# A change to a kernel

A Trainium2 kernel in raw Bass. Each change is traced through the code before it is run; then its result is given, and at the end why.

## The inputs

From the reference program:

~~~python
kernel_name = 'mk_conv_attn_hybrid_d4_conv_nchw256_r2_224a0c'
~~~

The reference program's inputs, by name, type and shape:

~~~text
x: float32 [4, 128, 32, 32]
L0_conv_theta_w: float32 [64, 128]
L0_conv_theta_b: float32 [64]
L0_conv_phi_w: float32 [64, 128]
L0_conv_phi_b: float32 [64]
L0_conv_g_w: float32 [64, 128]
L0_conv_g_b: float32 [64]
L0_conv_w_w: float32 [128, 64]
L0_conv_w_b: float32 [128]
L0_conv_gamma: float32 [128]
L0_conv_beta: float32 [128]
L1_conv_experts: float32 [8, 128, 128, 3, 3]
L1_conv_w_r1: float32 [128, 32]
L1_conv_b_r1: float32 [32]
L1_conv_w_r2: float32 [32, 8]
L1_conv_b_r2: float32 [8]
L1_conv_w_f1: float32 [16, 32]
L1_conv_b_f1: float32 [32]
L1_conv_w_f2: float32 [32, 1]
L1_conv_b_f2: float32 [1]
L2_attn_W_attn: float32 [128, 384]
L2_attn_W_proj: float32 [128, 128]
L2_ffn_attention_mask: float32 [8, 1, 1, 2048]
L2_ffn_wr: float32 [128, 1]
L2_ffn_br: float32 [1]
L2_ffn_w1: float32 [128, 512]
L2_ffn_b1: float32 [512]
L2_ffn_w2: float32 [512, 128]
L2_ffn_b2: float32 [128]
L3_attn_Wcq: float32 [128, 48]
L3_attn_q_norm_w: float32 [48]
L3_attn_Wq_nope: float32 [48, 512]
L3_attn_Wq_rope: float32 [48, 512]
L3_attn_Wckv: float32 [128, 32]
L3_attn_kv_norm_w: float32 [32]
L3_attn_Wk_nope: float32 [32, 512]
L3_attn_Wv: float32 [32, 512]
L3_attn_Wk_rope: float32 [128, 32]
L3_attn_W_imp: float32 [128, 1]
L3_attn_Wsel_k: float32 [128, 1024]
L3_attn_Wsel_v: float32 [128, 512]
L3_attn_Wwin_k: float32 [128, 1024]
L3_attn_Wwin_v: float32 [128, 512]
L3_attn_Wgate: float32 [128, 3]
L3_attn_Wproj: float32 [512, 128]
L3_ffn_gate_w: float32 [128, 8]
L3_ffn_gate_b: float32 [8]
L3_ffn_w1: float32 [8, 128, 512]
L3_ffn_b1: float32 [8, 512]
L3_ffn_w2: float32 [8, 512, 128]
L3_ffn_b2: float32 [8, 128]
~~~

## The kernel

This version passes the check below. Parts that the changes do not touch are left out, as marked.

~~~python
import itertools
import math
import numpy as np
import concourse.bass as bass
from concourse import mybir
from contextlib import ExitStack
F32 = mybir.dt.float32
F32R = mybir.dt.float32r
BF16 = mybir.dt.bfloat16
U32 = mybir.dt.uint32
ALU = mybir.AluOpType
ACT = mybir.ActivationFunctionType
AX = mybir.AxisListType
B, C, HW, N = 4, 128, 32, 1024
NT = N // 128
TT = B * NT
HALF = 512
# ... lines 18 to 50 left out
def stage_conv(nc, keep, P, T, ident, lohi, below, tri, identb, both, d):
    with ExitStack() as ctx:
# ... lines 53 to 125 left out
        with nc.Block() as block:
# ... lines 127 to 136 left out
            def _(act):
# ... lines 138 to 148 left out
                for b in range(B):
                    act.wait_ge(we_ready, b + 1)
                    nc.scalar.activation(WE[:, b, :], P[4][:, 0:C], ACT.Copy).then_inc(we_copied, 1)
# ... lines 152 to 160 left out
                for b in range(B):
                    act.wait_ge(padded, b + 1)
                    nc.scalar.activation(XPH[:, b, :, :], XP[:, b, :, :], ACT.Copy).then_inc(image_high, 1)
# ... lines 164 to 168 left out
                nc.scalar.activation(fq[:, :], P[2][0:LOW, :], ACT.Copy).then_inc(fq_copied, 1)
# ... lines 170 to 178 left out
                def keep_turned(b):
                    for u in range(2 * b, 2 * b + 2):
                        act.wait_ge(t_ready, u + 1)
                        nc.scalar.activation(T[:, 4 * u:4 * u + 4, :], P[4 + u % 2][:, :].rearrange("p (t c) -> p t c", t=4),
                                             ACT.Copy).then_inc(t_copied, 1)
                for k, (b, n) in enumerate(jobs):
# ... lines 185 to 187 left out
                    nc.scalar.activation(part(KDH, b, n), part(KD, b, n), ACT.Copy).then_inc(kernel_high, 1)
# ... lines 189 to 204 left out
            def _(pe):
# ... lines 206 to 298 left out
                def turn(b):
# ... lines 300 to 327 left out
            def _(dve):
# ... lines 329 to 386 left out
                nc.vector.tensor_tensor(sc[:, 3:4], vec[:, 2:3], sc[:, 1:2], ALU.subtract).then_inc(gn_stats, 1)
# ... lines 388 to 403 left out
                nc.vector.tensor_scalar(gmv[:, :, 0], gg[:, :, 0], sc[:, 3:4], None, ALU.subtract).then_inc(gvar, 1)
# ... lines 405 to 407 left out
                for b in range(B):
                    nc.vector.tensor_scalar(XP[:, b, 1:1 + HW, 1:1 + HW],
                                            X[:, b * N:(b + 1) * N].rearrange("p (h w) -> p h w", h=HW),
                                            gmv[:, b, 0:1], gq[:, b:b + 1], ALU.subtract, ALU.mult).then_inc(padded, 1)
# ... lines 412 to 426 left out
                nc.vector.tensor_tensor(lg[:, :, :], lg[:, :, :], lm[:, :, None].broadcast_to([C, B, E1]),
                                        ALU.subtract).then_inc(lsub, 1)
# ... lines 429 to 485 left out
def norm_scalar(nc, act, s, b, P, XC, ln):
    act.wait_ge(s["ln_var"], b + 1)
    nc.scalar.activation(ln["sd"][:, :], ln["va"][:, :], ACT.Sqrt).then_inc(s["ln_std"], 1)
    for h in range(2):
        act.wait_ge(s["xt_ready"], b * 2 + h + 1)
        nc.scalar.activation(XC[:, h * HALF:(h + 1) * HALF], P[h], ACT.Copy).then_inc(s["xc_ready"], 1)
# ... lines 492 to 505 left out
HEADS_AT = 96
# ... lines 507 to 550 left out
class Course:
    def __init__(self):
# ... lines 553 to 555 left out
        self.tiles.sort(key=lambda t: (t[0], t[1]))
        self.first = [[t[0] for t in self.tiles].index(p) for p in pairs]
        self.final = [f + 2 * p + 1 for p, f in enumerate(self.first)]
        self.adds = []
        for p in pairs:
            f = self.first[p]
            for k in range(f + 1, self.final[p] + 1):
                q0, w = self.tiles[k][2:4]
# ... lines 564 to 581 left out
        self.bank = {st: n % 3 for n, st in enumerate(jobs)}
# ... lines 583 to 591 left out
def stage_attn2(nc, keep, PS, P, T, ident, identb, masks, turned, d, rows_in):
    with ExitStack() as ctx:
# ... lines 594 to 601 left out
        KS = [sb("KS%d" % x, [128, H2, N], F32R) for x in range(2)]
# ... lines 603 to 607 left out
        RT, RQ, RL = sb("RT", [128, PAIR2]), sb("RQ", [128, 2, PAIR2 // 32]), sb("RL", [128, 2, PAIR2])
        YT = sb("YT", [128, 2, PAIR2])
        ones, zero = sb("ones", [128, D2]), sb("zero", [128, 1])
# ... lines 611 to 615 left out
        ring = lambda st: P[course.bank[st]]
        turning = lambda st: P[course.turn_bank[st]]
        COPIES = 12 * 16
        def after(eng, *events):
            values = {}
            for name, st in filter(None, events):
                values[name] = max(count[name][st], values.get(name, 0))
            for name, value in values.items():
                eng.wait_ge(s[name], value)
# ... lines 625 to 632 left out
        with nc.Block() as block:
# ... lines 634 to 638 left out
                    after(sp, ("reduced", ("qk", b, w, 1)), b > 1 and ("scored", ("score", b - 2, len(tiles) - 1, 0)))
# ... lines 640 to 650 left out
            def _(pool):
                def add(b, n):
                    p, q0, w, one, other = course.adds[n]
# ... lines 654 to 663 left out
                nc.gpsimd.memset(zero[:, :], 0.0).then_inc(s["ready"], 1)
                pool.wait_ge(s["ready"], 4)
                for x in range(2):
                    pool.dma_start(KS[x][HEADS_AT:HEADS_AT + H2, :, :], d["head_rows"]).then_inc(rows_in, 16)
# ... lines 668 to 671 left out
            def _(pe):
                def keep_clock():
                    for _ in range(40):
                        nc.tensor.matmul(P[7][:, 0:384], identb[:, :], masks.rearrange("p a n -> p (a n)"), start=True, stop=True)
# ... lines 676 to 694 left out
                def far_scores(st):
# ... lines 696 to 701 left out
                    bank, diagonal, rows = ring(st), c0 + w == (i + 1) * 128, slice(0, HEADS_AT)
# ... lines 703 to 717 left out
                def key_major(st):
                    _, b, k, part = st
                    p, c, q0, w, masked = tiles[k]
                    old = course.before_in_turn[st]
                    after(pe, old and ("taken", old), k == course.first[p] and part == 0 and ("taken", ("turn", b, p)))
                    each, whole, rows = HALF // w, masked and w == 128, slice(0, HEADS_AT + H2)
# ... lines 724 to 733 left out
                def values(st):
                    _, b, k = st
                    p, c, q0, w, _ = tiles[k]
# ... lines 737 to 744 left out
                    last.then_inc(s["weighed"], 1)
                def denominators(st):
# ... lines 747 to 751 left out
                    last.then_inc(s["summed"], 1)
# ... lines 753 to 789 left out
            def _(act):
# ... lines 791 to 793 left out
                def keep_tokens(st):
# ... lines 795 to 797 left out
                    nc.scalar.activation(XC[:, half * HALF:(half + 1) * HALF], ring(st), ACT.Copy).then_inc(s["copied"], 1)
                def round_product(st):
# ... lines 800 to 803 left out
                    nc.scalar.activation(HI[:, w, half * HALF:(half + 1) * HALF], ring(st), ACT.Copy).then_inc(s["copied"], 1)
                def keep_values(st):
                    _, b, half = st
                    after(act, ("filled", st), b > 1 and ("weighed", ("value", b - 2, len(tiles) - 1)))
                    nc.scalar.activation(V[:, b % 2, 4 * half:4 * half + 4, :].rearrange("p t c -> p (t c)"), ring(st), ACT.Copy)\
                        .then_inc(s["copied"], 1)
# ... lines 810 to 838 left out
            def _(dve):
# ... lines 840 to 865 left out
                def low_part(st):
# ... lines 867 to 869 left out
                    nc.vector.tensor_tensor(LO[:, w, cols], ring(st), HI[:, w, cols].bitcast(F32), ALU.subtract)\
                        .then_inc(s["reduced"], 1)
                def far_maxima(st):
# ... lines 873 to 878 left out
                    nc.vector.tensor_reduce(out, ring(st)[:, 0:heads * w].rearrange("p (h n) -> p h n", h=heads), AX.X, ALU.max,
                                            negate=True).then_inc(s["reduced"], 1)
# ... lines 881 to 884 left out
                def normalise(st):
                    _, b, p = st
                    x, bank = p % 2, P[6 + p % 2]
                    before = ("project", b, p - 2) if p > 1 else ("project", b - 1, p + 2) if b else None
                    after(dve, ("summed", ("sum", b, p)), ("weighed", ("value", b, course.final[p])))
                    nc.vector.transpose(RT[:, :], bank[:, PAIR2:]).then_inc(s["by_query"], 1)
                    after(dve, ("by_query", st))
                    nc.vector.reciprocal(RQ[:, x, :], RT[:, :].rearrange("p (b r) -> p b r", r=32)[:, :, 0]).then_inc(s["inverted"], 1)
                    after(dve, ("inverted", st))
                    nc.vector.transpose(RL[:, x, :].rearrange("p (b r) -> p b r", r=32),
                                        RQ[:, x, :, None].broadcast_to([128, PAIR2 // 32, 32])).then_inc(s["by_row"], 1)
                    after(dve, ("by_row", st), before and ("projected", before))
                    nc.vector.tensor_tensor(YT[:, x, :], bank[:, 0:PAIR2], RL[:, x, :], ALU.mult).then_inc(s["normal"], 1)
                def residual(st):
# ... lines 899 to 901 left out
                    nc.vector.tensor_tensor(t, t, P[6 + p % 2][:, 0:PAIR2], ALU.add).then_inc(s["residual"], 1)
# ... lines 903 to 924 left out
F = 4 * C
KEEP2 = N // 2 - 1
def rank_tiles(sb):
    return {"row": sb("rk_row", [128, N]), "col": sb("rk_col", [128, NT]), "cnt": sb("rk_cnt", [128, 2, NT]),
            "junk": sb("rk_junk", [128, NT, N], BF16), "same": sb("rk_same", [128, NT, 128], BF16), "rank": sb("rk_rank", [128, NT]),
            "least": sb("rk_least", [128, NT]), "one": sb("rk_one", [128, 1], BF16)}
# ... lines 931 to 934 left out
        last = nc.tensor.transpose(banks[t // 4][:, t % 4 * 128:(t % 4 + 1) * 128], rk["row"][:, t * 128:(t + 1) * 128], ident[:, :])
# ... lines 936 to 948 left out
def rank_vector(nc, dve, s, b, rk, below):
    row, col, cnt, junk = rk["row"], rk["col"], rk["cnt"], rk["junk"]
# ... lines 951 to 955 left out
        ins = nc.vector.scalar_tensor_tensor(out=rk["same"][:, t, :], in0=row[:, 128 * t:128 * t + 128], scalar=col[:, t:t + 1],
                                             in1=below[:, :], op0=ALU.is_equal, op1=ALU.mult, accum_out=cnt[:, 1, t:t + 1])
    ins.then_inc(s["rk"], 1)
def rank_vector_end(nc, dve, s, b, rk, earlier):
# ... lines 960 to 964 left out
    nc.vector.tensor_tensor(rk["rank"][:, 1:], rk["rank"][:, 1:], earlier[:, 1:NT], ALU.subtract).then_inc(s["rk"], 1)
# ... lines 966 to 982 left out
    parts, at = {}, 0
# ... lines 984 to 1014 left out
        last = nc.tensor.matmul(bank[:, t * E3:(t + 1) * E3], XT[:, t * 128:(t + 1) * 128], r["gw"][:, :], start=True, stop=True)
# ... lines 1016 to 1024 left out
        last = nc.tensor.matmul(to[:, (t + 1) * E3:].rearrange("p (t e) -> p t e", e=E3), r["ones"][:, :],
                                OH[:, i, t, None, :].broadcast_to([128, NT - 1 - t, E3]), start=False, stop=t == NT - 2)
# ... lines 1027 to 1030 left out
def keep_beside(nc, s, T, b, XA):
    nc.scalar.activation(XA[:, :, C:2 * C], T[:, of_batch(b), :], ACT.Copy).then_inc(s["beside"], 1)
def keep_turned(nc, act, s, i, XT, banks, other=False):
    for h in range(2):
# ... lines 1035 to 1037 left out
        nc.scalar.activation(XT[:, h * HALF:(h + 1) * HALF], banks[h], ACT.Copy).then_inc(s["xc_ready"], 1)
# ... lines 1039 to 1069 left out
def shift_logits(nc, dve, link, s, r, b, i, bank):
# ... lines 1071 to 1075 left out
    nc.vector.tensor_tensor(LG, LG, top[:, :, None].broadcast_to([128, NT, E3]), ALU.subtract).then_inc(s["shifted"], 1)
def choose_expert(nc, dve, link, s, r, b, i):
    wide = lambda a: a[:, :, None].broadcast_to([128, NT, E3])
    every = lambda a: a[:, None, :].broadcast_to([128, NT, E3])
    row = lambda n: r["RX"][:, n, of_batch(i)]
# ... lines 1081 to 1094 left out
def place_rows(nc, dve, link, s, r, b, i, XA, bank):
    row = lambda n: r["RX"][:, n, of_batch(i)]
# ... lines 1097 to 1105 left out
    nc.vector.tensor_tensor(r["SC"][:, of_batch(b)], row(6), r["tok"][:, of_batch(b)], ALU.add).then_inc(s["slot_ready"], 1)
# ... lines 1107 to 1112 left out
def stage_ffn3(nc, keep, PS, P, T, ident, d, slots, out, r, early, scattered):
    with ExitStack() as ctx:
# ... lines 1115 to 1134 left out
        with nc.Block() as block:
# ... lines 1136 to 1228 left out
            def _(act):
                def keep_tokens(e):
                    act.wait_ge(s["xt3_ready"], e + 1)
                    nc.scalar.activation(XT[:, e % 2, 0:HALF], P[0], ACT.Copy)
                    nc.scalar.activation(XT[:, e % 2, HALF:], P[1][:, 0:CAP - HALF], ACT.Copy).then_inc(s["xt3_copied"], 1)
# ... lines 1234 to 1307 left out
QUAD = 4
NQ = H3 // QUAD
DH = 64
VD = 32
QR_, KR_ = 48, 32
# ... lines 1313 to 1315 left out
CKW = KR_ + VD
LATENT = 3 * N + KEEP3 + 8
def stage_middle(nc, keep, P, T, ident, lohi, below, tri, latents, d, ahead):
    with ExitStack() as ctx:
# ... lines 1320 to 1327 left out
        w1, b1 = sf("w1", [C, F]), sf("b1", [128, 4])
        w2, b2 = sf("w2", [128, 4, C]), sf("b2", [128, C])
# ... lines 1330 to 1337 left out
        CF, XS, row = sb("CF", [CKW + QR_, N]), sb("XS", [C, KEEP3]), rk["row"]
# ... lines 1339 to 1356 left out
        shared, rows, hidden = P[0:2], P[2:4], P[4:6]
        outs = (P[6], P[5])
        kept, earlier, earlier2 = P[7][:, 0:KEEP3], P[7][:, 256:256 + NT], P[7][:, 272:272 + NT]
        means, counts, totals = P[7][:, 288:291], P[7][:, 304:304 + NT], P[7][:, 304 + NT:304 + 2 * NT]
        with nc.Block() as block:
# ... lines 1362 to 1405 left out
            def _(pe):
                def feed_rows(b):
# ... lines 1408 to 1412 left out
                    for h in range(2):
                        nc.tensor.matmul(rows[h], wrr[:, :], FXCs[b % 2][:, halves[h]], start=True, stop=True).then_inc(f["row_ready"], 1)
# ... lines 1415 to 1439 left out
                def project(b):
# ... lines 1441 to 1452 left out
                    for h in range(2):
                        nc.tensor.matmul(rows[h], wimpr[:, :], XC[:, halves[h]], start=True, stop=True).then_inc(s["row_ready"], 1)
# ... lines 1455 to 1531 left out
            def _(act):
                def feed_rows(b):
                    if b:
                        act.wait_ge(f["rk"], (b - 1) * RANK_STEPS + 2)
                    for h in range(2):
                        act.wait_ge(f["row_ready"], b * 2 + h + 1)
                        nc.scalar.activation(frk["row"][:, halves[h]], rows[h], ACT.Identity, bias=br[:, 0:1]).then_inc(f["row_copied"], 1)
# ... lines 1539 to 1543 left out
                def projected(b):
# ... lines 1545 to 1551 left out
                    for h in range(2):
                        act.wait_ge(s["row_ready"], b * 2 + h + 1)
                        nc.scalar.activation(row[:, halves[h]], rows[h], ACT.Copy).then_inc(s["row_copied"], 1)
                def latent_rows(b):
# ... lines 1556 to 1561 left out
                    for half in range(2):
                        act.wait_ge(s["lt_ready"], b * 2 + half + 1)
                        nc.scalar.activation(CF[:, halves[half]], shared[half][0:CKW + QR_, :], ACT.Copy).then_inc(s["lt_copied"], 1)
                    for half in range(2):
                        act.wait_ge(s["ckt_ready"], b * 2 + half + 1)
                        nc.scalar.activation(CKS[:, halves[half]], hidden[half], ACT.Copy).then_inc(s["ckt_round"], 1)
# ... lines 1568 to 1571 left out
                for i in range(B + 1):
# ... lines 1573 to 1586 left out
                    if i:
                        act.wait_ge(s["xs_ready"], i)
                        nc.scalar.activation(XS[:, :], kept, ACT.Copy).then_inc(s["xs_copied"], 1)
            @block.vector
            def _(dve):
# ... lines 1592 to 1630 left out
                def latent(b):
# ... lines 1632 to 1649 left out
                    nc.vector.tensor_scalar(gs[:, 2, :], means, gs[:, 1, 0:1], None, ALU.subtract).then_inc(s["gsub"], 1)
# ... lines 1651 to 1711 left out
ZS = 6
# ... lines 1713 to 1717 left out
    def __init__(self, events, credit=0):
        ahead = [key for key, early in events if early]
        self.at = {key: n for n, (key, _) in enumerate(events)}
        self.early = {key: n for n, key in enumerate(ahead)}
        self.total, self.credit, self.base = len(events), credit, credit + len(ahead)
# ... lines 1723 to 1735 left out
        assert key not in self.early or self.at[key] >= self.last_owned, key
        value = self.base + self.at[key] + 1 - self.total
        assert value >= 1, key
        return value
def attention_tiles():
# ... lines 1741 to 1743 left out
        tiles.append(own[0::2] + ([(2, (per * p - 1) * 128, 0, REACH, 1)] if p else []) + own[1::2])
        tiles.append([(1, 0, 0, HALF, None), (1, 128, 0, HALF, None)])
    for p in halves:
        tiles.append([(0, j * 128, 0, HALF, None) for j in range(per * p)] +
# ... lines 1748 to 1754 stand in the diff
score.4.3
# ... lines 1756 to 1763 stand in the diff
score.8.0 far.0.0 value.6.6 value.7.7 value.8.8 far.1.0 far.1.1
score.9.0 far.2.0 far.2.1 far.2.2 turn.1.0 far.2.3
score.9.1 far.3.0 far.3.1 ysum.1 far.3.2
score.10.0 far.3.3
score.11.0 far.4.0 far.4.1
score.11.1
score.11.2 far.4.2 far.4.3
score.11.3 double.k0 far.4.4 far.5.0 +load.own far.5.1 value.9.9 value.10.10 value.11.11 add.8 far.5.2 far.5.3 add.9 add.10 add.11 add.12 add.13 add.14 add.15
score.12.0 far.5.4 turn.1.1 far.5.5 join.4 far.6.0
score.12.1 far.6.1
# ... lines 1774 to 1782 stand in the diff
score.14.3
score.15.0 +rope.s far.7.2 far.7.3 turn.1.2
score.15.1 far.7.4 far.7.5 far.7.6
score.16.0 far.7.7 +tr.s +a.w1 join.7 +rope.w0 turn.1.3 +tr.w0 value.14.14 +rot.w1 value.15.15 value.16.16 +split.tr.s add.17 add.18 add.19 add.20
score.17.0
score.17.1
score.17.2 +a.q0 +split.tr.w0 +rot.q0
score.17.3 +rope.w1
# ... lines 1791 to 1797 stand in the diff
score.19.3
score.20.0
score.20.1 +near.0.2 +near.0.3 ysum.4
score.20.2
score.20.3 +near.1.0 +near.1.1
# ... lines 1803 to 1805 left out
score.21.3 +near.1.2 +rope.w2 +tr.w2 +rope.q1 +double.w1 project.4 +double.s +tr.q1 +double.w0 +near.1.3 +split.tr.w2 +split.tr.q1 value.19.19 add.22 value.20.20 add.23 value.21.21
score.22.0
score.22.1
score.22.2
score.22.3 +near.2.0 +near.2.1
# ... lines 1811 to 1817 stand in the diff
+score.2.0
+score.2.1
+score.3.0 +rope.w3 +v.vw.1 +rope.q2 ysum.5 +v.vs.0 +tr.w3 +split.tr.w3 +a.q3 +rot.q3 +double.w3 project.5 +value.0.0 +value.1.1 +value.2.2 +add.0 +add.1 +value.3.3 +add.2 +add.3 +add.4 +add.5 +add.6 +sum.0 +rope.q3 +norm.0
"""
class Plan:
    def __init__(self):
        by_z = attention_tiles()
        self.tiles = [(z, *t) for z, ts in enumerate(by_z) for t in ts]
        self.half = [z // 2 if z < 4 else z - 4 for z in range(ZS)]
        self.first = [sum(map(len, by_z[:z])) for z in range(ZS)]
        self.final = [f + len(ts) - 1 for f, ts in zip(self.first, by_z)]
        self.count = count = len(self.tiles)
        self.place, at = [], 0
# ... lines 1831 to 1840 left out
        for z in range(ZS):
            held = [None] * (HALF // REACH)
            for k in range(self.first[z], self.final[z] + 1):
                q0, w = self.tiles[k][3:5]
# ... lines 1845 to 1867 left out
    def needs(self, k):
        def of(k):
            z, x, c, q0, w, _ = self.tiles[k]
            start = self.half[z] * HALF + q0
            pairs = {("turn", 1 if x == 0 else 0, p) for p in range(start // PAIR, (start + w - 1) // PAIR + 1)}
            return pairs | {("double", "k%d" % (c // HALF) if x == 0 else "s" if x == 1 else "w%d" % (c // PAIR))}
        z, x = self.tiles[k][:2]
        return of(k) - set().union(*(of(other) for other in range(self.first[z - (x == 1)], k)))
    def arrange(self):
        place = lambda arg: int(arg) if arg.isdigit() else arg
# ... lines 1878 to 1901 stand in the diff
        self.rotated = events("rope", "rot")
        events("rope_added", "rope")
        events("wk_round", "wk")
        events("wk_split", "wk")
# ... lines 1906 to 1912 left out
        self.bank = {key: n % 3 for n, (key, _) in enumerate(self.jobs)}
        self.turn_bank = {key: 3 + n % 3 for n, (key, _) in enumerate(self.uses)}
        self.slot = {g: n % 2 for n, g in enumerate(st[2] for st in self.steps if st[1] == "a")}
    def value(self, name, key, q, at):
        places, count, times = self.sem[name]
        value = count.now(key, q) if places[key] <= at else count.past(key, q)
# ... lines 1919 to 1921 left out
    def all_of(self, name, passes):
        _, count, times = self.sem[name]
# ... lines 1924 to 1935 left out
def first_loads(ahead, d, entry, g):
    XC, XS, WQ, WKW, WKS, WVW, WVS = ahead[0:7]
# ... lines 1938 to 1942 left out
def stage_heads(nc, keep, PS, P, T, ident, identb, masks, turned, latents, d, slots, emptied, ahead, r, tri, scattered):
    with ExitStack() as ctx:
        def sb(name, shape, dt=F32):
            return ctx.enter_context(nc.sbuf_tensor("a3_" + name, shape, dt))
        QH, QL = sb("QH", [128, QUAD, N], F32R), sb("QL", [128, QUAD, N], F32R)
# ... lines 1948 to 1951 left out
        KS, KW = by_head[:, :, 0:KEEP3], by_head[:, :, KEEP3:]
        KSB = KSW[:, QUAD * SPAN:].rearrange("p (h n) -> p h n", h=QUAD)
        KWB = sb("KWB", [128, QUAD, N], F32R)
# ... lines 1955 to 1957 left out
        RT, RQ = sb("RT", [128, HALF]), sb("RQ", [128, HALF // 32])
        YB = sb("YB", [128, HALF])
        YA, YT = sb("YA", [128, 2, HALF]), sb("YT", [128, HALF])
        XC, XS, WQ, WKW, WKS, WVW, WVS, angles, TM, R, early = ahead
        CF = sb("CF", [CKW + QR_, N])
# ... lines 1963 to 1970 left out
        zero = sb("zero", [128, 1])
        ones = sb("ones", [128, VD])
        identr = sb("identr", [128, 128], F32R)
        plan = Plan()
        steps, tiles = plan.steps, plan.tiles
        s = {n: keep.enter_context(nc.semaphore("a3_" + n)) for n in (*plan.sem, "ready", "projection", "rows")}
        e = {n: keep.enter_context(nc.semaphore("a3_route_" + n)) for n in (*ROUTE_SEMS, "ld", "one")}
        turned_rows, both_banks = KT[:, 1, 0:2, :].rearrange("p h c -> p (h c)"), (P[1], P[2])
        keys, upper, vals = (K1, KS, KW), (K1B, KSB, KWB), (V1, VS, VW)
        ring = lambda key: P[plan.bank[key]]
        turning = lambda key: P[plan.turn_bank[key]]
        last_part = lambda k: ("score", k, plan.parts(k) - 1)
        tokens = lambda g: slice(2 * int(g[1:] or 0) * 128, (2 * int(g[1:] or 0) + 2) * 128)
        odd_even = lambda t, e, rows, cols: t[rows, e:QUAD:2, cols]
        consumer = {"a": "rope", "v": "copied", "tr": "reduced", "k1": "reduced", "near": "reduced", "far": "reduced"}
        def after(eng, q, at, *events):
            values = {}
            for name, key in filter(None, events):
                value = plan.value(name, key, q, at)
                if value is not None:
                    values[name] = max(value, values.get(name, 0))
            for name, value in values.items():
                eng.wait_ge(s[name], value if q is None else q * plan.a_pass(name) + value)
        def exp_of(k, q0=None, w=None):
# ... lines 1995 to 2007 left out
        with nc.Block() as block:
            @block.sync
            def _(sp):
# ... lines 2011 to 2027 left out
                def double(name, q, at):
                    if name[0] == "k":
                        half = int(name[1])
                        after(sp, q, at, ("copied", ("k1", 2 * half + 1)))
                        cols, low, high = slice(half * HALF, half * HALF + HALF), K1, K1B
                    else:
                        after(sp, q, at, ("copied", ("tr", name)))
                        c = 256 * int(name[1]) if name[0] == "w" else 0
                        cols, low, high = slice(c, c + 256), {"w": KW, "s": KS}[name[0]], {"w": KWB, "s": KSB}[name[0]]
# ... lines 2037 to 2059 left out
            def _(pool):
                def rope(g, q, at):
                    x = plan.slot[g]
                    after(pool, q, at, ("rope", ("rot", g)))
                    r = R[:, x, :, :, :, :].rearrange("p a h k c -> p (a h) k c")
                    for c in (0, VD // 2):
                        other = VD // 2 - c
# ... lines 2067 to 2072 stand in the diff
                        return
                    total = KT[:, z % 2, :, q0:q0 + w]
                    first = n == 0 or plan.adds[n - 1][0] != z
                    after(pool, q, at, ("taken", last_part(k)), first and ("scored", ("sum", (z - 2) % ZS)),
                          one is None and ("added", ("add", n - 1)))
                    one_in = total if one is None else exp_of(one, q0, w)
                    other_in = zero[:, 0:1, None].broadcast_to([128, QUAD, w]) if other is None else exp_of(other, q0, w)
# ... lines 2080 to 2086 stand in the diff
                        after(pool, q, at, ("y_added", ("ysum", 2 * p + 1)), ("proj_ready", ("project", 9 - z)))
                        nc.gpsimd.tensor_tensor(YT[:, :], YA[:, p, :], YB[:, :], ALU.add).then_inc(s["y_added"], 1)
                def one_pass(q):
                    for at, (ahead, what, *args) in enumerate(steps):
                        if plan.left_out(q, ahead):
# ... lines 2092 to 2097 stand in the diff
                            branch_sum(args[0], q, at)
                            if isinstance(q, int) and args[0] == 4:
                                pool.wait_ge(emptied, 16)
                                send_rows(nc, pool, e, r, 0, 0, early[0], slots, scattered)
                nc.gpsimd.memset(ones[:, :], 1.0).then_inc(s["ready"], 1)
                nc.gpsimd.memset(zero[:, :], 0.0).then_inc(s["ready"], 1)
                nc.gpsimd.memset(r["ones"][:, :], 1.0).then_inc(e["one"], 1)
                nc.gpsimd.tensor_copy(r["trib"][:, :], tri[:, :]).then_inc(e["one"], 1)
                for x in (2, 1, 0):
                    pool.dma_start(upper[x][DH:DH + ROWS, :, :], d["branch_rows"][:, x, :, 0:upper[x].shape[2]]).then_inc(s["rows"], 16)
# ... lines 2108 to 2114 left out
            def _(pe):
# ... lines 2116 to 2146 left out
                def value_product(key, q, at):
                    _, kind, x = key
                    after(pe, q, at, ("ld_own", ("load", "own")) if kind == "v1" else ("ld_next", ("load", "next")), bank_free(key, q))
                    src, w, nt = {"v1": (CF, WV, 4), "vw": (XC, WVW, 4), "vs": (XS, WVS, 2)}[kind]
                    for t in range(nt):
                        c = (4 * x + t) * 128
                        last = nc.tensor.matmul(ring(key)[:, t * 128:(t + 1) * 128], src[:, c:c + 128], w[:, :],
                                                start=True, stop=True)
                    last.then_inc(s["filled"], 1)
                def near_scores(key, q, at):
                    _, i, n = key
# ... lines 2158 to 2166 stand in the diff
                                                start=m == 0, stop=x == 1 and m == 1)
                    if x == 2:
                        add = masks[:, 1:3, :].rearrange("p a n -> p (a n)")[:, 256 - w:]
                        last = nc.tensor.matmul(bank[:, 0:2 * w].rearrange("p (m w) -> p m w", m=2), identb[:, :],
                                                add[:, None, :].broadcast_to([128, 2, w]), start=False, stop=True)
                    last.then_inc(s["filled"], 1)
                def far_scores(key, q, at):
                    _, i, n = key
                    h0, heads, c0, w = chunk(i, n)
                    made = [("reduced", ("split", "k1", 1 if i == 0 else 3))] if n == 0 and i in (0, 4) else []
                    after(pe, q, at, bank_free(key, q), *made)
                    bank, diagonal = ring(key), c0 + w == (i + 1) * 128
# ... lines 2179 to 2186 left out
                def turn_maxima(key, q, at):
                    _, x, p = key
                    i = 2 * p + 1
                    made = ("reduced", ("near", i, QUAD - 1)) if x == 0 else ("joined", ("join", i)) if i > 3 else \
# ... lines 2191 to 2196 left out
                def key_major(key, q, at):
                    _, k, part = key
                    z, x, c, q0, w, mask = tiles[k]
                    p = plan.half[z]
                    made = []
# ... lines 2202 to 2209 left out
                    for m in range(each):
# ... lines 2211 to 2213 left out
                        last = nc.tensor.matmul(out, upper[x][0:DH + ROWS, h, c:c + 128], QL[0:DH + ROWS, h, start:start + w],
                                                start=False, stop=mask is None and m == each - 1)
                    if mask is not None:
# ... lines 2217 to 2219 left out
                                                start=False, stop=True)
                    last.then_inc(s["scored"], 1)
                def values(k0, k1, q, at):
                    z, x = tiles[k0][0:2]
# ... lines 2224 to 2230 stand in the diff
                    for k in range(k0, k1 + 1):
                        _, _, c, q0, w, _ = tiles[k]
                        if by_product(z, q):
                            for h in range(QUAD):
                                nc.tensor.matmul(P[0][h * VD:(h + 1) * VD, q0:q0 + w], ones[:, :], exp_of(k)[:, h, :],
                                                 start=k == plan.first[z], stop=k == plan.final[z])
                        for h in range(QUAD):
                            last = nc.tensor.matmul(P[6 + z % 2][h * VD:(h + 1) * VD, q0:q0 + w],
                                                    vals[x][:, c // 128, h * VD:(h + 1) * VD], exp_of(k)[:, h, :],
                                                    start=k == plan.first[z], stop=k == plan.final[z], skip_group_check=x == 2)
                        last.then_inc(s["weighed"], 1)
# ... lines 2242 to 2257 left out
                def keep_clock(count, bank=P[7]):
                    for _ in range(count):
                        nc.tensor.matmul(bank[:, 0:384], identb[:, :], masks.rearrange("p a n -> p (a n)"), start=True, stop=True)
                def one_pass(g, q):
                    for at, (ahead, *key) in enumerate(steps):
# ... lines 2263 to 2281 left out
                        elif what == "score":
                            if q is None and key == ("score", 0, 0):
                                pe.wait_ge(s["rows"], 48)
# ... lines 2285 to 2317 left out
            def _(act):
                def copy_group(key, q, at):
                    g = key[1]
                    old = plan.before([e for e in plan.jobs if e[0][0] == "a"], key, q, lambda o: plan.slot[o[1]] == plan.slot[g])
                    after(act, q, at, ("filled", key), old and ("filled", ("tr", old[1])))
                    nc.scalar.activation(TM[:, plan.slot[g], :, 0:DH - VD], ring(key).rearrange("p (a c) -> p a c", c=DH)[:, :, 0:DH - VD],
                                         ACT.Copy).then_inc(s["copied"], 1)
# ... lines 2325 to 2336 stand in the diff
                    for e in range(2):
                        last = nc.scalar.activation(K1[0:DH, 2 * u + e, half * HALF:(half + 1) * HALF], ring(key)[e * DH:(e + 1) * DH, :],
                                                    ACT.Copy)
                    last.then_inc(s["copied"], 1)
                def keep_values(key, q, at):
                    _, kind, x = key
                    dst, nt, gate = {"v1": (V1, 4, 0), "vs": (VS, 2, 1), "vw": (VW, 4, 2)}[kind]
                    after(act, q, at, ("ld_own", ("load", "own")), ("filled", key))
                    nc.scalar.activation(dst[:, 4 * x:4 * x + nt, :].rearrange("p t c -> p (t c)"), ring(key)[:, 0:nt * 128],
                                         ACT.Identity, scale=gates[:, gate:gate + 1]).then_inc(s["copied"], 1)
                def round_weights(q, at):
                    after(act, q, at, ("ld_own", ("load", "own")))
                    nc.scalar.activation(WKH[:, :, :], WK1[:, :, :], ACT.Copy).then_inc(s["wk_round"], 1)
# ... lines 2350 to 2407 left out
            def _(dve):
                def rotate(g, q, at):
                    x, c = plan.slot[g], 2 * int(g[1:] or 0)
                    v = ring(("a", g)).rearrange("p (a h c) -> p a h c", a=2, h=QUAD)[:, :, :, 32:]
                    both = [128, 2, QUAD, 2, VD]
                    old = plan.before(plan.rotated, ("rot", g), q, lambda other: plan.slot[other[1]] == x)
                    after(dve, q, at, ("copied", ("a", g)), old and ("rope_added", ("rope", old[1])))
# ... lines 2415 to 2421 stand in the diff
                            half, u = divmod(key[1], QUAD // 2)
                            cols, h = slice(half * HALF, (half + 1) * HALF), 2 * u + e
                            high, low = K1[0:DH, h, cols], K1[DH:, h, cols]
                        else:
                            g, bank = key[1], bank.rearrange("p (u c) -> p u c", u=2)
                            keys_of = {"q": QH, "w": KW, "s": KS}[g[0]]
                            high = odd_even(keys_of, e, slice(0, DH), tokens(g))
                            low = odd_even(QL, e, slice(0, DH), tokens(g)) if g[0] == "q" else \
# ... lines 2430 to 2435 left out
                    last.then_inc(s["reduced"], 1)
                def split_weights(q, at):
                    after(dve, q, at, ("wk_round", ("wk",)))
                    nc.vector.tensor_tensor(WKL[0:CKW, :, :], WK1[0:CKW, :, :], WKH[0:CKW, :, :].bitcast(F32),
                                            ALU.subtract).then_inc(s["wk_split"], 1)
                def near_maxima(key, q, at):
# ... lines 2442 to 2445 left out
                    nc.vector.tensor_reduce(NM[:, i, DH:].rearrange("p (h x) -> p h x", x=3)[:, h:h + 2, x],
                                            ring(key)[:, 0:2 * w].rearrange("p (h n) -> p h n", h=2), AX.X, ALU.max,
                                            negate=True).then_inc(s["reduced"], 1)
                def far_maxima(key, q, at):
# ... lines 2450 to 2454 left out
                    else:
                        out = NM[:, i, DH:].rearrange("p (h x) -> p h x", x=3)[:, h0:h0 + heads, 0]
                    nc.vector.tensor_reduce(out, ring(key)[:, 0:heads * w].rearrange("p (h n) -> p h n", h=heads), AX.X, ALU.max,
                                            negate=True).then_inc(s["reduced"], 1)
                def join_maxima(i, q, at):
                    after(dve, q, at, ("reduced", ("far", i, len(plan.chunks[i]) - 1)))
# ... lines 2461 to 2479 stand in the diff
                def residual(z, b, q, at):
                    p, per = plan.half[z], HALF // 128
                    after(dve, q, at, ("proj_ready", ("project", z)))
                    t = T[:, bass.ds(b * NT + per * p, per), :].rearrange("p a c -> p (a c)")
                    nc.vector.tensor_tensor(t, t, P[6 + z % 2], ALU.add).then_inc(s["residual"], 1)
                def one_pass(b, q):
                    for at, (ahead, *key) in enumerate(steps):
# ... lines 2487 to 2491 left out
                        elif what == "split":
                            split(key[1:], q, at)
                        elif what == "wk":
                            split_weights(q, at)
                        elif what == "near":
                            near_maxima(key, q, at)
                        elif what == "far":
                            far_maxima(key, q, at)
                        elif what == "join":
# ... lines 2501 to 2506 stand in the diff
                            first_rows(key)
                def first_rows(key):
                    if key == ("join", 7):
                        row_moments(nc, r, T, 0, 0)
                        row_moments(nc, r, T, 1, 1).then_inc(e["stat"], 1)
# ... lines 2512 to 2518 stand in the diff
                        choose_expert(nc, dve, link, e, r, 0, 0)
                        place_rows(nc, dve, link, e, r, 0, 0, early[0], P[2])
                    elif key == ("project", 4):
# ... lines 2522 to 2529 left out
                for n, name in enumerate(name for name in plan.sem if plan.sem[name][1].credit):
                    nc.vector.memset(MX[:, n // 8, n // 4 % 2, n % 4:n % 4 + 1], 0.0).then_inc(s[name], plan.sem[name][1].credit)
# ... lines 2532 to 2542 left out
        P = [PS[:, i, :] for i in range(8)]
# ... lines 2544 to 2546 left out
        identb, both = sb("identb", [128, 128], BF16), sb("masks", [128, 7, 128], BF16)
# ... lines 2548 to 2579 left out
def host_arrays(i):
# ... lines 2581 to 2603 left out
    nope, rope = a["L3_attn_Wq_nope"].reshape(48, H3, 32), a["L3_attn_Wq_rope"].reshape(48, H3, 32)
# ... lines 2605 to 2663 left out
~~~

## The check

Each version is built for the chip and then run in the instruction-level simulator with its race detector on. The run must end, and the outputs must be finite and agree with the reference within bounds. A version can fail by a data race, a semaphore race, a deadlock, NaN or inf, wrong values, a read of memory that it has not written, or a refusal by the build. The simulator fills memory that was never written with NaN and refuses most reads of bytes that still belong to an earlier tile. The race detector takes semaphore waits and drains, with what follows from them, as order. Queue order serves between TensorE's matmuls and transposes, except in the row-tile case below; on another engine it does not order a compute instruction's write after an earlier compute instruction's read, whatever the distance. It also counts as data races, when nothing orders them, two engines on one PSUM bank and 32-partition quadrant, reads included; two matmuls from different row tiles of one tiling mode into one bank and quadrant; and two Pool instructions in which different Q7 cores both read or both write the same 16 partitions, the cores being counted from each operand's start partition. A wait on an engine's compute instruction covers its earlier compute instructions. Most reads of SBUF or PSUM bytes last written under another tensor's name are refused, padding included.

## Change 1, to the kernel above

~~~diff
--- before.py
+++ after.py
@@ -1748,7 +1748,7 @@
                      [(0, (per * p + i) * 128, i * 128, HALF - i * 128, 2) for i in range(per)])
     return tiles
 ORDER = """
-wk tr.q2 tr.q3 split.tr.q2 split.tr.q3
+tr.q2 tr.q3 split.tr.q2 split.tr.q3 wk
 score.4.0
 score.4.1 v.v1.0 near.4.0
 score.4.2
@@ -1756,8 +1756,8 @@
 score.5.0 +load.next near.4.1 near.4.2 near.4.3
 score.5.1 near.5.0
 score.5.2
-score.5.3 near.5.1 near.5.2 v.v1.1 near.5.3 near.6.0 value.4.4 near.6.1 near.6.2 near.6.3 turn.0.2 near.7.0 value.5.5 add.7 near.7.1 near.7.2 k1.0 near.7.3
-score.6.0 split.k1.0 k1.1 sum.1 norm.1 turn.0.3 k1.2 split.k1.1 split.k1.2
+score.5.3 near.5.1 near.5.2 v.v1.1 near.5.3 near.6.0 value.4.4 near.6.1 near.6.2 near.6.3 turn.0.2 near.7.0 value.5.5 add.7 near.7.1 near.7.2 k1.0 near.7.3 scale.0
+score.6.0 split.k1.0 k1.1 sum.1 norm.1 scale.1 turn.0.3 k1.2 split.k1.1 split.k1.2
 score.6.1 k1.3 split.k1.3
 score.7.0
 score.7.1
@@ -1774,9 +1774,9 @@
 score.12.2
 score.12.3 far.6.2 far.6.3
 score.13.0
-score.13.1 far.6.4 far.6.5 join.5 sum.2 norm.2 +a.s
+score.13.1 far.6.4 far.6.5 join.5 sum.2 norm.2 scale.2 +a.s
 score.13.2
-score.13.3 +rot.s far.6.6 far.6.7 value.12.12 add.16 sum.3 norm.3 value.13.13 +a.w0 +rot.w0 join.6 far.7.0
+score.13.3 +rot.s far.6.6 far.6.7 value.12.12 add.16 sum.3 norm.3 scale.3 value.13.13 +a.w0 +rot.w0 join.6 far.7.0
 score.14.0 far.7.1
 score.14.1
 score.14.2
@@ -1791,7 +1791,7 @@
 score.18.0 ysum.3
 score.18.1 +tr.w1
 score.18.2
-score.18.3 +v.vw.0 +rope.q0 +tr.q0 sum.4 +split.tr.w1 norm.4 value.17.17 value.18.18 add.21 +split.tr.q0 +a.w2 +rot.w2 +a.q1
+score.18.3 +v.vw.0 +rope.q0 +tr.q0 sum.4 +split.tr.w1 norm.4 scale.4 value.17.17 value.18.18 add.21 +split.tr.q0 +a.w2 +rot.w2 +a.q1
 score.19.0
 score.19.1 double.k1
 score.19.2 +rot.q1 +near.0.0 +near.0.1
@@ -1811,7 +1811,7 @@
 score.23.0 +near.2.2 +near.2.3
 score.23.1 +double.w2 +near.3.0 add.24 +near.3.1 +turn.0.0
 score.24.0 +near.3.2 +near.3.3 +a.w3 +a.q2 +rot.q2
-+score.0.0 +turn.0.1 value.22.22 add.25 value.23.23 value.24.24 add.26 +rot.w3 add.27 sum.5 norm.5
++score.0.0 +turn.0.1 value.22.22 add.25 value.23.23 value.24.24 add.26 +rot.w3 add.27 sum.5 norm.5 scale.5
 +score.0.1
 +score.1.0
 +score.1.1
@@ -1878,24 +1878,30 @@
         return [(word[0] == "+", *map(place, word.lstrip("+").split("."))) for word in ORDER.split()]
     def count_events(self):
         found = {}
-        def events(name, *whats, times=1, credit=0):
+        def queries(key):
+            return key[0] == "tr" and key[1][0] == "q"
+        def events(name, *whats, times=1, credit=0, only=None):
             rows = [(at, tuple(st[1:]), st[0]) for at, st in enumerate(self.steps) if st[1] in whats]
+            rows = [row for row in rows if only is None or only(row[1])]
             if name == "weighed":
                 rows = [(at, ("value", k), early) for at, key, early in rows for k in range(key[1], key[2] + 1)]
             found[name] = ({key: at for at, key, _ in rows}, Count([(key, early) for _, key, early in rows], credit), times)
             return [(key, early) for _, key, early in rows]
         self.jobs = events("filled", "a", "tr", "k1", "v", "near", "far")
-        events("copied", "a", "tr", "k1", "v")
+        events("copied", "a", "tr", "k1", "v", only=lambda key: not queries(key))
         events("reduced", "near", "far", "split")
+        events("upper", "tr", only=queries)
+        events("lower", "tr", only=lambda key: queries(key) and key[1] in ("q2", "q3"))
+        events("lower_first", "tr", only=lambda key: queries(key) and key[1] in ("q0", "q1"))
         events("joined", "join")
         self.uses = events("scored", "score", "turn", "sum", credit=16)
         events("taken", "score", "turn")
         events("weighed", "value", credit=8)
         events("added", "add", credit=8)
         events("by_query", "norm", credit=8)
-        events("inverted", "norm")
-        events("by_row", "norm")
-        events("normal", "norm", credit=12)
+        events("inverted", "scale")
+        events("by_row", "scale")
+        events("normal", "scale", credit=12)
         events("y_added", "ysum", credit=8)
         events("proj_ready", "project", credit=4)
         events("residual", "project", credit=4)
@@ -2067,6 +2073,12 @@
                         last = nc.gpsimd.tensor_tensor(TM[:, x, :, 32 + c:48 + c], r[:, :, 0, c:c + 16],
                                                        r[:, :, 1, other:other + 16], ALU.add)
                     last.then_inc(s["rope_added"], 1)
+                def copy_upper(key, q, at):
+                    g = key[1]
+                    after(pool, q, at, ("upper", key))
+                    high = QH[0:DH, :, tokens(g)].bitcast(F32)
+                    nc.gpsimd.tensor_tensor(QH[DH:, :, tokens(g)], high, zero[0:DH, :, None].broadcast_to([DH, QUAD, 256]),
+                                            ALU.subtract).then_inc(s["lower"], 1)
                 def add(n, q, at):
                     z, k, q0, w, one, other = plan.adds[n]
                     if by_product(z, q):
@@ -2080,7 +2092,7 @@
                     nc.gpsimd.tensor_tensor(total, one_in, other_in, ALU.add).then_inc(s["added"], 1)
                 def branch_sum(z, q, at):
                     p = plan.half[z]
-                    after(pool, q, at, ("normal", ("norm", z)))
+                    after(pool, q, at, ("normal", ("scale", z)))
                     if z < 4:
                         nc.gpsimd.tensor_tensor(YA[:, p, :], YA[:, p, :], YB[:, :], ALU.add).then_inc(s["y_added"], 1)
                     else:
@@ -2092,6 +2104,8 @@
                             continue
                         if what == "rope":
                             rope(args[0], q, at)
+                        elif what == "tr" and args[0] in ("q2", "q3"):
+                            copy_upper(("tr", args[0]), q, at)
                         elif what == "add":
                             add(args[0], q, at)
                         elif what == "ysum":
@@ -2158,9 +2172,8 @@
                     made = {0: ("s", "w0", "q0"), 2: ("w1", "q1"), 4: ("q2",), 6: ("q3",)}[i] if n == 0 and i % 2 == 0 else ()
                     bank, x, w, c0 = ring(key), *near_part(i, n)
                     after(pe, q, at, bank_free(key, q))
-                    if i == 4 and n == 0:
-                        keep_clock(9, bank)
-                    after(pe, q, at, *(("reduced", ("split", "tr", g)) for g in made))
+                    after(pe, q, at, *(("reduced", ("split", "tr", g)) for g in made),
+                          *(("lower" if g in ("q2", "q3") else "lower_first", ("tr", g)) for g in made if g[0] == "q"))
                     for m in range(2):
                         h = 2 * (n % 2) + m
                         last = nc.tensor.matmul(bank[:, m * w:(m + 1) * w], QH[:, h, i * 128:(i + 1) * 128], keys[x][:, h, c0:c0 + w],
@@ -2224,7 +2237,7 @@
                     made = []
                     if k0 == plan.first[z]:
                         made = [("copied", {0: ("v", "v1", 1), 1: ("v", "vs", 0), 2: ("v", "vw", 1)}[x]),
-                                ("residual", ("project", z + 4)) if z < 2 else ("normal", ("norm", z - 2))]
+                                ("residual", ("project", z + 4)) if z < 2 else ("normal", ("scale", z - 2))]
                     if by_product(z, q) and k0 == plan.first[z]:
                         made.append(("reduced", ("far", NT - 1, len(plan.chunks[NT - 1]) - 1)))
                     after(pe, q, at, ("taken", last_part(k1)), *made)
@@ -2325,12 +2338,21 @@
                 def round_turned(key, q, at):
                     g = key[1]
                     after(act, q, at, ("filled", key))
-                    for rows in (slice(0, DH), slice(DH, 128))[:2 if g[0] == "q" else 1]:
-                        for e in range(2):
-                            last = nc.scalar.activation(odd_even({"q": QH, "w": KW, "s": KS}[g[0]], e, rows, tokens(g)),
-                                                        ring(key)[e * DH:(e + 1) * DH, :].rearrange("p (u c) -> p u c", u=2),
-                                                        ACT.Copy, scale=0.125 if g[0] == "q" else 1.0)
-                    last.then_inc(s["copied"], 1)
+                    high = {"q": QH, "w": KW, "s": KS}[g[0]]
+                    for e in range(2):
+                        last = nc.scalar.activation(odd_even(high, e, slice(0, DH), tokens(g)),
+                                                    ring(key)[e * DH:(e + 1) * DH, :].rearrange("p (u c) -> p u c", u=2),
+                                                    ACT.Copy, scale=0.125 if g[0] == "q" else 1.0)
+                    if g[0] != "q":
+                        last.then_inc(s["copied"], 1)
+                    else:
+                        last.then_inc(s["upper"], 1)
+                        if g in ("q0", "q1"):
+                            after(act, q, at, ("upper", key))
+                            for e in range(2):
+                                last = nc.scalar.activation(odd_even(high, e, slice(DH, 128), tokens(g)),
+                                                            odd_even(high, e, slice(0, DH), tokens(g)).bitcast(F32), ACT.Copy)
+                            last.then_inc(s["lower_first"], 1)
                 def round_product(key, q, at):
                     half, u = divmod(key[1], QUAD // 2)
                     after(act, q, at, ("filled", key))
@@ -2415,7 +2437,7 @@
                     nc.vector.tensor_tensor(R[:, x, :, :, :, :], v[:, :, :, None, :].broadcast_to(both),
                                             angles[:, c:c + 2, None, :, :].broadcast_to(both), ALU.mult).then_inc(s["rope"], 1)
                 def split(key, q, at):
-                    after(dve, q, at, ("copied", key))
+                    after(dve, q, at, ("upper" if key[0] == "tr" and key[1][0] == "q" else "copied", key))
                     for e in range(2):
                         bank = ring(key)[e * DH:(e + 1) * DH, :]
                         if key[0] == "k1":
@@ -2461,19 +2483,20 @@
                     nc.vector.tensor_reduce(NM[:, i, DH:].rearrange("p (h x) -> p h x", x=3)[:, :, 0],
                                             MX[:, i % 2, :, :].rearrange("p a h -> p h a"), AX.X, ALU.min).then_inc(s["joined"], 1)
                 def normalise(z, q, at):
-                    p, bank = plan.half[z], P[6 + z % 2]
                     sums, summed = turning(("sum", z)), ("scored", ("sum", z))
                     if by_product(z, q):
                         sums, summed = P[0], ("weighed", ("value", plan.final[z]))
+                    after(dve, q, at, summed, ("normal", ("scale", (z - 1) % ZS)))
+                    nc.vector.transpose(RT[:, :], sums).then_inc(s["by_query"], 1)
+                def weigh_sums(z, q, at):
+                    p, bank = plan.half[z], P[6 + z % 2]
                     own = z < 4 and z % 2 == 0
-                    after(dve, q, at, summed, ("normal", ("norm", (z - 1) % ZS)))
-                    nc.vector.transpose(RT[:, :], sums).then_inc(s["by_query"], 1)
                     after(dve, q, at, ("by_query", ("norm", z)))
                     nc.vector.reciprocal(RQ[:, :], RT[:, :].rearrange("p (b r) -> p b r", r=32)[:, :, 0]).then_inc(s["inverted"], 1)
-                    after(dve, q, at, ("inverted", ("norm", z)))
+                    after(dve, q, at, ("inverted", ("scale", z)))
                     nc.vector.transpose(RT[:, :].rearrange("p (b r) -> p b r", r=32),
                                         RQ[:, :, None].broadcast_to([128, HALF // 32, 32])).then_inc(s["by_row"], 1)
-                    after(dve, q, at, ("by_row", ("norm", z)), ("weighed", ("value", plan.final[z])),
+                    after(dve, q, at, ("by_row", ("scale", z)), ("weighed", ("value", plan.final[z])),
                           not own and ("y_added", ("ysum", {1: 5, 3: 1, 4: 3, 5: 4}[z])))
                     nc.vector.tensor_tensor(YA[:, p, :] if own else YB[:, :], bank[:, :], RT[:, :], ALU.mult)\
                         .then_inc(s["normal"], 1)
@@ -2501,6 +2524,8 @@
                             join_maxima(key[1], q, at)
                         elif what == "norm":
                             normalise(key[1], q, at)
+                        elif what == "scale":
+                            weigh_sums(key[1], q, at)
                         elif what == "project":
                             residual(key[1], b, q, at)
                         if isinstance(q, int):
@@ -2512,7 +2537,7 @@
                         row_statistics(nc, dve, e, r, 0, slice(0, 2 * NT))
                         row_inverse(nc, dve, e, r, 0, slice(0, 2 * NT))
                         row_norm(nc, e, r, T, 0, 0, early[0])
-                    elif key == ("norm", 4):
+                    elif key == ("scale", 4):
                         row_norm(nc, e, r, T, 1, 1, early[1])
                         dve.wait_ge(e["ld"], 96)
                         shift_logits(nc, dve, link, e, r, 0, 0, P[1])
~~~

### Trace

1. The hunks in order.
- ORDER line 1: `wk` moves behind `split.tr.q3`; touches `wk_round`, `wk_split`, WKH, WKL.
- ORDER: new steps `scale.0` (after `near.7.3`), `scale.1` to `scale.5` (each directly after its `norm.z`).
- `count_events`: query `tr` keys leave `copied`; new semaphores `upper`, `lower`, `lower_first`; `inverted`, `by_row`, `normal` are keyed by `scale`.
- Pool: new `copy_upper`, reads `QH[0:DH]` and `zero[0:DH]`, writes `QH[DH:]`, for q2 and q3.
- `branch_sum` and `values`: `normal` key renamed to `scale`.
- `near_scores`: `keep_clock(9, bank)` removed; waits on `lower` or `lower_first` added.
- `round_turned`: PSUM is copied to rows 0:64 only; for q0 and q1 ScalarE copies rows 0:64 to 64:128.
- `split`: waits on `upper` for query keys.
- `normalise` is cut into a transpose and `weigh_sums`; RT, RQ, YA, YB, `P[6 + z % 2]`.
- `first_rows`: key `("norm", 4)` becomes `("scale", 4)`.

2. `copy_upper`, shapes and legality. With `DH = 64`, `QUAD = 4`, `tokens("q2")` is 512:768 and `tokens("q3")` is 768:1024. Output, `high` and the broadcast zero are all [64, 4, 256]. All three are SBUF, so GpSimd may touch them. The output is F32R written by GpSimd; the Trainium skill does not say whether that dtype is accepted there, and the verdict does not rest on it. `zero` is written by `nc.gpsimd.memset(zero[:, :], 0.0)` over 128 partitions before the passes. `high` is written by ScalarE under the name QH and `after(pool, q, at, ("upper", key))` waits on the last activation, which covers e = 0.

3. Which Q7 cores touch which partitions? The check counts cores from each operand's start partition. In `copy_upper` every operand has 64 partitions: reads of 0..63 fall to cores 0-3, and writes of 64..127, starting at 64, also fall to cores 0-3. The q2 and q3 calls use the same mapping, so they agree with each other. The read of `zero[0:DH]` starts at 0, as do `zero[:, 0:1, None]` in `add` and the memset: core k on partitions 16k..16k+15 in all of them.

4. Neighbours on the Pool queue: is the rule tied to the same bytes or only to the same 16 partitions? As stated, it counts "two Pool instructions in which different Q7 cores both read or both write the same 16 partitions". `copy_upper` writes partitions 64..79 with core 0. The other Pool compute instructions of a pass write full-height tiles: `rope` writes `TM[:, x, :, ...]`, `add` writes `KT[:, z % 2, :, ...]`, `branch_sum` writes YA or YT, each with core 4 on partitions 64..79. So a 128-partition Pool write that is unordered with `copy_upper` meets the rule. The Trainium skill, GPSIMD Engine Reference, states that consecutive Pool instructions are no barrier between cores, each core starting the next instruction once its own share is done.

5. Is such a pair ordered? Pool steps at the end of a pass: `+rope.w3`, `+rope.q2`, `ysum.5`, `+add.0` to `+add.6`, `+rope.q3`; then the next pass opens with `tr.q2`, hence `copy_upper(q2)`.
- Its only wait is `upper` at `("tr","q2")`, raised by ScalarE after `filled` of `tr.q2`. The lines of the PE transpose's waits are left out. It reads TM slot of q2, written by `rope.q2`, so a wait on `rope_added` for q2 fits; that covers Pool work up to `rope.q2`.
- `rope.q3` comes later on Pool than `rope.q2`. PE issues `tr.q2` before `tr.q3`, so a wait for `rope.q3` stands behind `tr.q2`. PE's `+sum.0` precedes `tr.q2` and consumes KT up to `add.6`, which can order the adds, but `+rope.q3` stands after `+sum.0` in ORDER.
- Nothing printed makes `copy_upper(q2)` wait on `rope_added` for q3. `rope.q3` writes TM on partitions 64..127 with cores 4-7; the next Pool instruction writes QH on partitions 64..127 with cores 0-3, with no chain between them. That is the counted race, met at the first `tr.q2`, since the prologue also runs `+rope.q3`.

6. The following neighbour. After `copy_upper(q3)` comes `add.7`, waiting on `taken` of tile 5 or so. PE's `near.4.0` waits `lower` for q2 and `near.6.0` waits `lower` for q3, both ahead of the later scores, yet `score.5.3` precedes `near.6.0` on the line. `add.7` waits `("taken", last_part(k))` and `("scored", ("sum", ...))`; if k is 4 or 5, that chain does not pass through `near.6.0`, so `add.7` writing KT with cores 4-7 is a second candidate against `copy_upper(q3)`. The value of k comes from lines left out.

7. Readers and earlier readers of `QH[DH:]`. New readers: `near_scores` waits `lower` for i = 4 (q2), i = 6 (q3), `lower_first` for i = 0 (q0), i = 2 (q1). Earlier-pass readers on PE precede `tr.g` in the PE queue, and `upper` follows `filled` of `tr.g`, which covers them. DVE `split` reads `high` rows 0:64 and writes QL, no overlap with the write to rows 64:128. The ScalarE copy for q0/q1 waits on its own `upper` before reading: closed by `after(act, q, at, ("upper", key))`. Values: `x - 0` and a Copy of already rounded data equal the former second copy.

8. Semaphore counts. `upper`: 4 per pass (q0, q1 early, q2, q3 not); `lower`: 2; `lower_first`: 2, both early. Each has one incrementing engine. `copy_group` waits on `("filled", ("tr", ...))`, `double` on `("copied", ("tr", name))` for w and s only; these keys still exist.

9. `scale.0` delayed across a pass. `+norm.0` transposes into RT at the end of the pass; `scale.0` runs before `norm.1`, which waits `("normal", ("scale", 0))`. RT has no other writer between. `P[6]` holds z = 0 until `scale.0`; the next writer is `value.6.6` (z = 2: tiles 0-3, 4-5, then 6), waiting `("normal", ("scale", 0))`, and it stands after `scale.0`. The sum bank is freed by `by_query`, still keyed on `norm`. `norm.0` (early) waits on `scale.5`; with credit 12 the prologue value is 12 + 0 + 5 + 1 − 6 = 12, met by the credit. `normal` now has no early event, all six in-pass.

10. Removed `keep_clock(9, bank)` carried no wait; `bank_free` remains. The moved `wk` is consumed by `k1.0`, far later, through `wk_split`.

11. Weighing. The norm/scale split, the new counts and the QH hand-offs close on printed waits. The open item is step 5: a Pool write starting at partition 64 with cores 0-3, directly after `rope.q3`'s full-height write, with only `upper` between. If the detector applied the rule only to overlapping bytes, the version would pass; the rule is worded by partitions. The forecast is a data race at the first `copy_upper`.

Verdict before the run: it fails with a data race (chance of passing: 33 in 100).

### Result

The version failed with a data race.

~~~text
RaceCondition: Serialization hazard (Pool instruction with Q7 core 4 writing SBUF partitions 64-79 then Pool instruction with Q7 core 0 writing SBUF partitions 64-79): the earlier instruction is Pool instruction #128 and engine Pool is only synchronized with Pool instructions through #126 when the current instruction issues; two Q7 cores both reading, or both writing, the same 16 SBUF partitions at the same time can corrupt data and hang the Pool engine (seen on trn2 hardware). Make the Pool engine wait for the earlier instruction's completion before it issues the current one.
Earlier instruction:
I-6756 :  PL TensorTensor out=[dt.float32@ahead_set+2864:[[4864, 128], [64, 8], [1, 16]]] in=[dt.float32@ahead_set+3856:[[4864, 128], [64, 8], [1, 16]], dt.float32@ahead_set+3872:[[4864, 128], [64, 8], [1, 16]]] op=AluOpType.add  update:S[a3_rope_added]++1
Current instruction:
I-6768 :  PL TensorTensor wait:S[a3_upper]>=R[Pool_tmp_6765] out=[dt.float32r@a3_QH_set+262656:[[4096, 64], [1024, 4], [1, 256]]] in=[dt.float32@a3_QH_set+512:[[4096, 64], [1024, 4], [1, 256]], dt.float32@a3_zero_set:[[1, 64], [0, 4], [0, 256]]] op=AluOpType.subtract  update:S[a3_lower]++1
~~~

## Trying a fix

Step 5 found it: #128, core 4, is `rope.q3` (`a3_rope_added`); the current core-0 write is `copy_upper`; Pool is synchronized through #126. It needs `rope_added` for q3 before, and its own `lower` after, since `add.7` has the same slip behind `copy_upper(q3)`.

~~~diff
--- before.py
+++ after.py
@@ -2076,8 +2076,9 @@
                 def copy_upper(key, q, at):
                     g = key[1]
-                    after(pool, q, at, ("upper", key))
+                    after(pool, q, at, ("upper", key), ("rope_added", ("rope", "q3")))
                     high = QH[0:DH, :, tokens(g)].bitcast(F32)
                     nc.gpsimd.tensor_tensor(QH[DH:, :, tokens(g)], high, zero[0:DH, :, None].broadcast_to([DH, QUAD, 256]),
                                             ALU.subtract).then_inc(s["lower"], 1)
+                    after(pool, q, at, ("lower", key))
                 def add(n, q, at):
                     z, k, q0, w, one, other = plan.adds[n]
~~~

`rope.q3` is the last Pool step of a pass, so its completion covers all earlier Pool compute writes. The wait on `lower` holds every later Pool instruction until the half-height write is done. Neither wait closes a cycle: `rope.q3` is already queued ahead. The risk lies in left-out count code, where the past value of an early key must be allowed, and in a second fault from the RT split. Chance of passing: 78 in 100.

The patched version passed the check.

The run confirms that the two waits together pass; it was not run on a chip. They cure the fault by completion waits, and give up the overlap of Pool's cores on both sides of `copy_upper`. The `rope_added` wait repeats for q3, and the `lower` wait for q2 orders two copies with one core mapping. Naming `rope.q3` and saying that `add.7` "has the same slip" rest on left-out lines. No run tested the `lower` wait alone.

## Why change 1 failed

The rule comes from the check and the message: in two unordered Pool instructions, different Q7 cores must not both read or both write the same 16 partitions, the cores being counted from each operand's start partition.

`rope` stood in the passing kernel too, but there ScalarE wrote `QH[DH:]` and the printed Pool compute writes all started at partition 0, so each core kept to its own partitions.

The message says that such a pair can corrupt data and hang the Pool engine, and that this was seen on trn2 hardware.

The trace in hindsight. Step 5 decided it, on the core count of step 3.

The result settles step 11's doubt, since the rule fired with no shared bytes, and step 2's, since the build accepted the float32r output.

Step 6's second candidate, `add.7`, is closed in the patched version by the `lower` wait; whether that wait is needed was not run.

Resting on left-out lines: step 5 (the `tr` waits, the prologue), step 6 (k), step 7 (`split` writing QL), step 9 (`by_query` freeing the bank), step 10 (`wk_split`). Step 9's sum does come to 12, but `scale.5` stands before `+norm.0`, so `value` calls `count.now`, and the printed lines do not show that the formula belongs to that method. Step 11 therefore says too much where it has the norm/scale split, the counts and the QH hand-offs close on printed waits.

To carry over. When a change adds a Pool instruction, compare the start partitions of its operands with those of the Pool instructions before and after it. Where different cores would both read or both write the same 16 partitions, the check wants the two ordered by a completion wait, direct or through other engines, or by an explicit drain, even when they share no bytes.
